# A change to a kernel

A Trainium2 kernel in raw Bass. Each change is traced through the code before it is run; then its result is given, and at the end why.

## The inputs

From the reference program:

~~~python
kernel_name = 'mk_sandwich_d1_jaxref_r8_e04fa8'
_drawn_inputs = setup_inputs
def setup_inputs(seed: int=0):
    np.random.seed(seed)
    _w = jnp.asarray
    def _L0_attn_setup():
        import jax, jax.numpy as jnp
        import numpy as np
        DIM = 256
        HIDDEN = 256
        HEADS = 4
        HD = HIDDEN // HEADS
        EPS = 1e-06
        BATCH = 4
        SEQ = 256
        key = jax.random.key(seed)
        k0, k1, k2, k3 = jax.random.split(key, 4)
        s = 0.02
        x = jax.random.normal(k0, (BATCH, SEQ, DIM), dtype=jnp.float32)
        W_in = jax.random.normal(k1, (HIDDEN, DIM), dtype=jnp.float32) * s
        W_gate = jax.random.normal(k2, (4 * HIDDEN, HIDDEN), dtype=jnp.float32) * s
        b_gate = jnp.zeros((4 * HIDDEN,), dtype=jnp.float32)
        rms_w = jnp.ones((HD,), dtype=jnp.float32)
        W_out = jax.random.normal(k3, (DIM, HIDDEN), dtype=jnp.float32) * s
        return {'x': x, 'W_in': W_in, 'W_gate': W_gate, 'b_gate': b_gate, 'rms_w': rms_w, 'W_out': W_out}
    _L0_attn_in = _L0_attn_setup()
    def _L0_ffn_setup():
        import jax, jax.numpy as jnp
        import numpy as np
        ALPHA = 1.702
        LIMIT = 7.0
        TOP_K = 4
        B, S, H = (1, 128, 256)
        E, D = (16, 256)
        key = jax.random.key(seed)
        ks = jax.random.split(key, 7)
        s = 0.02
        return {'hidden_states': jax.random.normal(ks[0], (B, S, H), dtype=jnp.float32), 'router_weight': jax.random.normal(ks[1], (E, H), dtype=jnp.float32) * s, 'router_bias': jax.random.normal(ks[2], (E,), dtype=jnp.float32) * s, 'gate_up_proj': jax.random.normal(ks[3], (E, H, 2 * D), dtype=jnp.float32) * s, 'gate_up_proj_bias': jax.random.normal(ks[4], (E, 2 * D), dtype=jnp.float32) * s, 'down_proj': jax.random.normal(ks[5], (E, D, H), dtype=jnp.float32) * s, 'down_proj_bias': jax.random.normal(ks[6], (E, H), dtype=jnp.float32) * s}
    _L0_ffn_in = _L0_ffn_setup()
    _d = {'L0_attn_x': _L0_attn_in['x'], 'L0_attn_W_in': _L0_attn_in['W_in'], 'L0_attn_W_gate': _L0_attn_in['W_gate'], 'L0_attn_b_gate': _L0_attn_in['b_gate'], 'L0_attn_rms_w': _L0_attn_in['rms_w'], 'L0_attn_W_out': _L0_attn_in['W_out'], 'L0_ffn_router_weight': _L0_ffn_in['router_weight'], 'L0_ffn_router_bias': _L0_ffn_in['router_bias'], 'L0_ffn_gate_up_proj': _L0_ffn_in['gate_up_proj'], 'L0_ffn_gate_up_proj_bias': _L0_ffn_in['gate_up_proj_bias'], 'L0_ffn_down_proj': _L0_ffn_in['down_proj'], 'L0_ffn_down_proj_bias': _L0_ffn_in['down_proj_bias']}
    _x0 = _d['L0_attn_x']
    _d['L0_attn_x'] = jax.random.normal(jax.random.fold_in(jax.random.key(seed), 1), (16, 256, 256), dtype=_x0.dtype)
    del _x0
    return _d
def setup_inputs(seed=0):
    import zlib
    import numpy as np
    out = dict(_drawn_inputs(seed))
    spreads = {'L0_attn_b_gate': (0.0, 0.1), 'L0_attn_rms_w': (1.0, 0.2)}
    factors = {}
    for name, (base, spread) in spreads.items():
        noise = np.random.default_rng([zlib.crc32(name.encode()), seed]).standard_normal(out[name].shape)
        drawn = base * np.exp(spread * noise) if base else spread * noise
        out[name] = jnp.asarray(drawn.astype(out[name].dtype))
    for name, factor in factors.items():
        out[name] = (out[name] * factor).astype(out[name].dtype)
    return out
~~~

## The kernel

This version passes the check below. Parts that the changes do not touch are left out, as marked.

~~~python
import concourse.bass as bass
from concourse import mybir
from contextlib import ExitStack
import math
import numpy as np
P = 128
BATCH, SEQ, DIM = 16, 256, 256
TOKENS = BATCH * SEQ
HEADS, HD = 4, 64
PAIRS = 2
KT = DIM // P
BLK = 512
BT = BLK // P
NBLK = TOKENS // BLK
NTILE = TOKENS // P
GATES = 4 * DIM
CHUNKS = GATES // P
E, TOPK, FF = 16, 4, 256
# ... lines 19 to 21 left out
ZROWS = TOKENS * TOPK
TILES = -(-(ZROWS + E * (P - 1)) // P)
UN = 8
# ... lines 25 to 28 left out
TURNS = -(-TILES // UN)
TILES = TURNS * UN
HELD = 12
SPARE = TILES - ZROWS // P
# ... lines 33 to 35 left out
LN_EPS, RMS_EPS = 1e-5, 1e-6
MAGIC = float(0x5F3759DF)
SUMS = 2
PART = 1024
PARTS_GU, PARTS_DN = E * KT * 2 * FF // PART, E * KT * DIM // PART
PARTS = PARTS_GU + PARTS_DN
LATE = 6
AHEAD = 3
# ... lines 44 to 46 left out
C_IDENT, C_HALF, C_IOTA, C_BASE, C_DEST, C_SEL = 0, 128, 130, 146, 162, 178
# ... lines 48 to 80 left out
        self.eng, self.sem, self.n, self.turn = eng, sem, 0, 0
# ... lines 82 to 98 left out
def build(nc, x, w_in, w_gate, b_gate, rms_w, w_out, w_router, b_router, w_gu, b_gu, w_dn, b_dn,
# ... lines 100 to 105 left out
    ds = bass.ds
    ctx = ExitStack()
    with ctx:
        def sb(name, shape, dt=f32):
            return ctx.enter_context(nc.sbuf_tensor(name, shape, dt))
        def sem(name):
            return ctx.enter_context(nc.semaphore(name))
        routed = nc.dram_tensor("routed", [PAD0 + SPARE * P, ROW], f32, kind="Internal").ap()
        neg_mem = nc.dram_tensor("neg_mem", [E, 2 * FF], f32, kind="Internal").ap()
        bias_mem = nc.dram_tensor("bias_mem", [E, 2 * FF], f32, kind="Internal").ap()
        routed16 = routed.bitcast(f16)
        pairs = routed.rearrange("r (c two) -> (r c) two", two=2)
        sums = [nc.dram_tensor(f"sums{a}", [TOKENS + (E + SPARE) * P, DIM], f32, kind="Internal").ap() for a in range(SUMS)]
        X = sb("X", [P, NTILE, DIM])
        W = sb("W", [P, (PARTS + AHEAD) * PART])
# ... lines 121 to 126 stand in the diff
        tab_m = sb("tab_m", [1, TILES], i32)
        tab_pad = sb("tab_pad", [1, E], i32)
        small = sb("small", [P, 1024])
        arena = sb("arena", [P, 11552])
        PS = ctx.enter_context(nc.psum_tensor("PS", [P, 8, 512], f32))
        W16 = W[:, :].bitcast(f16)
        KBf = W[:, 0:B_LEN]
        last_rows = w_gu[P - 1:P, :].rearrange("o (e k x) -> o e k x", e=E, k=KT)[:, :, KT - 1, :]
        ident = K[:, C_IDENT:C_IDENT + P]
        triB, oneB = KB[:, B_TRI:B_TRI + P], KB[:, B_ONE:B_ONE + P]
        at = [0]
        def cut(n, parts=P):
            lo = at[0]
            at[0] += n
            assert at[0] <= 11552
            return arena[0:parts, lo:lo + n]
        WcT = cut(KT * GATES).rearrange("p (k g) -> p k g", k=KT)
        WoT = cut(PAIRS * DIM).rearrange("p (k g) -> p k g", k=PAIRS)
        WrT = cut(KT * E).rearrange("p (k g) -> p k g", k=KT)
        xn = cut(BT * DIM).rearrange("p (j d) -> p j d", j=BT)
        xT = cut(KT * BLK).rearrange("p (k t) -> p k t", k=KT)
        stage = at[0]
        g_o = [cut(PAIRS * BLK).rearrange("p (k t) -> p k t", k=PAIRS) for _ in range(2)]
        cell = [cut(PAIRS * BLK).rearrange("p (k t) -> p k t", k=PAIRS) for _ in range(2)]
        WgT = arena[:, stage:stage + KT * GATES].rearrange("p (k g) -> p k g", k=KT)
        WiT = arena[:, stage + KT * GATES:stage + KT * GATES + KT * DIM].rearrange("p (k g) -> p k g", k=KT)
        g_i, g_c, csq, g_f, cn, hT, yn, x2T = [
            W[:, n * PART:(n + 1) * PART].rearrange("p (k t) -> p k t", k=k)
# ... lines 155 to 164 stand in the diff
        at[0] = 0
        xrow = [cut(DIM).bitcast(f16) for _ in range(UN)]
        xq = [cut(DIM).bitcast(f16).rearrange("p (k t) -> p k t", k=2 * KT) for _ in range(NX)]
        meta = [cut(2) for _ in range(MU)]
        identY = cut(P)
        xT16 = PS[:, 3, 0:DIM].bitcast(f16)
        ah, al = [[cut(DIM // 2).bitcast(f16).rearrange("p (k t) -> p k t", k=KT) for _ in range(2)]
                  for _ in range(2)]
        up, glu = [[cut(FF) for _ in range(2)] for _ in range(2)]
        sg, act_ = [[cut(FF) for _ in range(NB)] for _ in range(2)]
# ... lines 175 to 185 stand in the diff
            sat[0] += n
            assert sat[0] <= 1024
            v = small[0:parts, lo:lo + n]
            return v if dt == f32 else v.bitcast(dt)
        bG = tiny(CHUNKS)
        rmsw = tiny(1)
        r_sub = tiny(E)
        mv1 = tiny(NTILE * 2).rearrange("p (j s) -> p j s", s=2)
        r1 = tiny(NTILE)
        nv, na, nb_, ny = tiny(NTILE), tiny(NTILE), tiny(NTILE), tiny(NTILE)
        st2 = tiny(BT * 6).rearrange("p (j s) -> p j s", s=6)
        mv2 = tiny(BT * 2).rearrange("p (j s) -> p j s", s=2)
        mv3 = tiny(BT * 2).rearrange("p (j s) -> p j s", s=2)
        mr1 = tiny(NTILE)
        rs = tiny(BT + BT * HEADS)
        r2, mr2, mr3 = tiny(BT), tiny(BT), tiny(BT)
        rT = tiny(P, parts=BT * HEADS)
        top = tiny(BT * 8).rearrange("p (j s) -> p j s", s=8)
        topi = tiny(BT * 8, u32).rearrange("p (j s) -> p j s", s=8)
        logit = tiny(BT * E).rearrange("p (j s) -> p j s", s=E)
        topf = tiny(BT * TOPK).rearrange("p (j s) -> p j s", s=TOPK)
# ... lines 207 to 212 stand in the diff
        cnt_i = tiny(1, i32, parts=E)
        ssq = tiny(PARTS)
        peak, peak_all, expo = tiny(1), tiny(1), tiny(1, i32)
        w_scale = [tiny(1), tiny(1)]
        gu_one, gu_inv, act_scale, y_inv = tiny(1), tiny(1), tiny(1), tiny(1)
        gu_hi, gu_lo, glu_hi, tanh_scale = tiny(1), tiny(1), tiny(1), tiny(1)
        oh = sb("oh", [P, BT, TOPK, E])
        prod = sb("prod", [P, BT, TOPK, E])
        ident16 = sb("ident16", [P, P], f16)
        slot_e = sb("slot_e", [P, BT, E])
        chosen = sb("chosen", [P, BT, E], bf16)
        before = sb("before", [P, E], bf16)
        mstep = sb("mstep", [P, E])
        ended = xT[0:E, 0, 0:TILES]
        rowf = xT[0:1, 1, 0:TILES]
        erow = xT[0:1, 1, 256:256 + TILES]
        s_const, s_w, s_moe, s_gate = sem("s_const"), sem("s_w"), sem("s_moe"), sem("s_gate")
        s_last = sem("s_last")
        s_late, squared, peak_ready, peak_mm = sem("s_late"), sem("squared"), sem("peak_ready"), sem("peak_mm")
        scale_ready, high_done, low_done = sem("scale_ready"), sem("high_done"), sem("low_done")
        s_x = [sem(f"s_x{b}") for b in range(2)]
# ... lines 234 to 240 stand in the diff
        u_ready = sem("u_ready")
        cell_ready, csq_ready, ms_mm = sem("cell_ready"), sem("csq_ready"), sem("ms_mm")
        rms_ready, rT_mm, rT_ready, rb_mm = sem("rms_ready"), sem("rT_mm"), sem("rT_ready"), sem("rb_mm")
        cn_ready, tanh_ready, h_ready = sem("cn_ready"), sem("tanh_ready"), sem("h_ready")
        y_mm, r2_ready, yn_ready = sem("y_mm"), sem("r2_ready"), sem("yn_ready")
        r1_ready, r3_ready = sem("r1_ready"), sem("r3_ready")
# ... lines 247 to 255 left out
        x_in = [sem(f"x_in{u}") for u in range(UN)]
        x_mm, xq_ready, ident16_ready = sem("x_mm"), sem("xq_ready"), sem("ident16_ready")
        meta_in = [sem(f"meta_in{u}") for u in range(MU)]
        identY_ready = sem("identY_ready")
        gu_mm = sem("gu_mm")
        sg_ready, act_ready = sem("sg_ready"), sem("act_ready")
# ... lines 262 to 273 stand in the diff
        def steps(eng, step, link=None, per=0):
            for s in range(3):
                step(s, s)
# ... lines 277 to 286 left out
        def held(table, top, eng, first, n):
            _, values = nc.values_load_multi_w_load_instructions(
# ... lines 289 to 308 left out
        def _(sp):
# ... lines 310 to 312 left out
            sp.sem_inc(y2_ready, 2)
            def load_x(b):
                sp.dma_start(X[:, BT * b:BT * (b + 1), :], x_v[:, BT * b:BT * (b + 1), :]).then_inc(s_x[b % 2], 16)
# ... lines 316 to 327 left out
            sp.dma_start(brow, b_gu).then_inc(s_w, 16)
            sp.dma_start(nrow, last_rows.rearrange("o e x -> (o e) x")).then_inc(nrow_in, 16)
            sp.dma_start(r_sub, w_router[P - 1:P, KT - 1, :].to_broadcast([P, E])).then_inc(s_w, 16)
# ... lines 331 to 340 stand in the diff
            sp.dma_start(bias_mem, brow).then_inc(bias_out, 16)
            sp.wait_ge(nrow_ready, 1)
            sp.dma_start(neg_mem, nrow).then_inc(nrow_out, 16)
            def load_weights(lo, hi, done):
                w, first = (w_gu, 0) if lo < PARTS_GU else (w_dn, PARTS_GU)
                sp.dma_start(W[:, (lo + AHEAD) * PART:(hi + AHEAD) * PART],
                             w[:, (lo - first) * PART:(hi - first) * PART]).then_inc(done, 16)
# ... lines 348 to 351 left out
            sp.wait_ge(minus_done, 16 * E)
            sp.wait_ge(bias_out, 16)
# ... lines 354 to 365 stand in the diff
            sp.wait_ge(tab_ready, 1)
            pad = K[:, C_PAD - DIM:C_SPARE]
            for e in range(E):
                first = sp.value_load(tab_pad[0:1, e:e + 1], min_val=e * REGION, max_val=e * REGION + TOKENS)
                sp.dma_start(routed[ds(first, P), :], pad).then_inc(pad_sent, 16)
# ... lines 371 to 374 left out
            for j in range(TILES):
                if len(rows_at) == j:
                    rows_at += held(tab_row, PAD0 + (SPARE - 1) * P, mybir.EngineType.SP, j, min(HELD, TILES - j))
                    pairs_at += held(tab_m, (PAD0 + (SPARE - 1) * P) * (ROW // 2) + DIM // 2 + E - 1,
                                     mybir.EngineType.SP, j, min(HELD, TILES - j))
                u = j % UN
                if j >= UN:
                    sp.wait_ge(x_mm, j + 1 - UN)
                sp.dma_start(xrow[u], routed16[ds(rows_at[j], P), 0:2 * DIM]).then_inc(x_in[u], 16)
                if j >= MU:
                    sp.wait_ge(y_sent[u], 16 * (j // UN - 1))
                sp.dma_start(meta[j % MU], pairs[ds(pairs_at[j], P, ROW // 2), :]).then_inc(meta_in[j % MU], 16)
# ... lines 387 to 394 stand in the diff
            mm = nc.tensor.matmul
            pe.wait_ge(s_gate, 16 * 2)
            for n in range(2):
                for m in range(KT):
                    for k in range(KT):
                        last = mm(PS[:, 2 * n + m, :], WiT[:, k, m * P:(m + 1) * P],
                                  WgT[:, k, n * 512:(n + 1) * 512], start=(k == 0), stop=(k == KT - 1))
                    last.then_inc(wc_mm, 1)
            def transposes_x(t):
                pe.wait_ge(xn_ready, t + 1)
                for k in range(KT):
                    for j in range(BT):
                        last = nc.tensor.transpose(PS[:, k, j * P:(j + 1) * P], xn[:, j, k * P:(k + 1) * P], ident)
# ... lines 408 to 424 left out
            def rms_transpose(t):
                pe.wait_ge(rms_ready, t + 1)
                nc.tensor.transpose(PS[0:BT * HEADS, 6, P:2 * P], rs[:, BT:BT + BT * HEADS], ident).then_inc(rT_mm, 1)
# ... lines 428 to 472 left out
            def peaks(which):
                pe.wait_ge(peak_ready, which + 1)
                nc.tensor.transpose(PS[:, 2, which * P:(which + 1) * P], spread[which], ident).then_inc(peak_mm, 1)
            def step(s, s0, i=None):
                new, mid, old = on(s0, 0), on(s0, 1), on(s0, 2)
# ... lines 478 to 507 left out
            mm(PS[0:E, 1, 0:1], before[:, :], KB[:, B_ONE:B_ONE + 1], start=True, stop=True).then_inc(cnt_mm, 1)
            pe.wait_ge(nt_ready, 1)
            mm(PS[0:E, 2, 0:1], K[0:E, C_TRI16:C_TRI16 + E], nt_col, start=True, stop=True).then_inc(end_mm, 1)
            pe.wait_ge(cmp_ready, 1)
            mm(PS[0:1, 3, 0:TILES], K[0:E, C_TRI16 + E - 1:C_TRI16 + E], ended, start=True, stop=True)
            mm(PS[0:1, 4, 0:TILES], dl_col, ended, start=True, stop=True).then_inc(tab_mm, 1)
# ... lines 514 to 516 left out
            def row_transposes(j):
                pe.wait_ge(x_in[j % UN], 16 * (j // UN + 1))
# ... lines 519 to 539 left out
            def down(j, e):
                pe.wait_ge(y2_ready, j + 1)
# ... lines 542 to 545 left out
                for k in range(KT):
                    hi, lo = [w[:, h * PART // 2 + k * DIM:h * PART // 2 + (k + 1) * DIM] for h in range(2)]
                    mm(acc, ah[j % 2][:, k, :], hi, start=(k == 0), stop=False)
                    mm(acc, ah[j % 2][:, k, :], lo, start=False, stop=False)
                    last = mm(acc, al[j % 2][:, k, :], hi, start=False, stop=(k == KT - 1))
                last.then_inc(y2_mm, 1)
            def tile_step(j, new, old):
                if j + 1 < TILES:
                    row_transposes(j + 1)
                if 0 <= j - A_LAG < TILES:
                    act_transposes(j - A_LAG)
                if j >= D_LAG:
                    down(j - D_LAG, old)
                if j < TILES:
                    gate_up(j, new)
            pe.wait_ge(ident16_ready, 1)
# ... lines 562 to 597 stand in the diff
                return nc.scalar.activation(o, i, ACT.Copy, **kw)
            for n in range(2):
                for m in range(KT):
                    act.wait_ge(wc_mm, 2 * n + m + 1)
                    copy(WcT[:, m, n * 512:(n + 1) * 512], PS[:, 2 * n + m, :]).then_inc(wc_copy, 1)
            def evac_x(t):
                for k in range(KT):
                    act.wait_ge(xT_mm, 2 * t + (k + 1))
                    copy(xT[:, k, :], PS[:, k, :]).then_inc(xT_ready, 1)
            def gate_chunk(t, c, s0):
# ... lines 608 to 615 left out
                nc.scalar.activation((g_c, g_i, g_f, g_o[s0 % 2])[kind][:, q, :], PS[:, 2 + c % 2, :],
                                     ACT.Exp if kind == 1 else ACT.Tanh, bias=bG[:, c:c + 1],
                                     scale=1.0 if kind < 2 else 0.5).then_inc(gate_act, 1)
                if c == 5:
                    act.wait_ge(gate_act, 8 * t + 6)
                    copy(g_f, g_f, bias=0.5, scale=0.5).then_inc(f_ready, 1)
            def norm_x(t):
                for j in range(BT):
                    n = ds(BT * t + j, 1)
# ... lines 625 to 632 stand in the diff
                                                ACT.Identity, bias=mr3[:, j:j + 1], scale=rs[:, j:j + 1])
                last.then_inc(x2_ready, 1)
            def row_high(t, par):
                act.wait_ge(x2_ready, t + 1)
                act.wait_ge(rows_free, t + 1)
                copy(rows16[par][:, :, 0:DIM], x2, scale=float(2 ** X_BITS)).then_inc(hi_ready, 1)
            def square(t, par, later):
                act.wait_ge(cell_ready, t + 1)
                if later:
                    act.wait_ge(ms_mm, t)
                nc.scalar.activation(csq, cell[par], ACT.Square).then_inc(csq_ready, 1)
            def rms_row(t):
                act.wait_ge(rT_mm, t + 1)
                copy(rT, PS[0:BT * HEADS, 6, P:2 * P]).then_inc(rT_ready, 1)
            def tanh_c(t):
                act.wait_ge(cn_ready, t + 1)
                nc.scalar.activation(cn, cn, ACT.Tanh, scale=rmsw).then_inc(tanh_ready, 1)
# ... lines 650 to 656 stand in the diff
                last.then_inc(yn_ready, 1)
            def evac_x2(t):
                for k in range(KT):
                    act.wait_ge(x2T_mm, 2 * t + (k + 1))
                    copy(x2T[:, k, :], PS[:, k, :]).then_inc(x2T_ready, 1)
# ... lines 662 to 664 left out
            def squares(c):
                act.wait_ge(squared, c + 1)
                nc.scalar.activation(junk, source(c), ACT.Square, accum_out=ssq[:, ds(c, 1)]).then_inc(squared, 1)
            def high(c, down):
                act.wait_ge(low_done, c + 1)
                hi, lo = halves(c, down)
                nc.scalar.activation(hi, source(c).rearrange("p (e x) -> p e x", e=2 if down else 1), ACT.Copy,
                                     scale=w_scale[down]).then_inc(high_done, 1)
            def step(s, s0, i=None):
                new, mid, old = on(s0, 0), on(s0, 1), on(s0, 2)
# ... lines 675 to 678 left out
                for c in range(CHUNKS):
                    if c == 4 and old:
                        evac_x2(s - 2)
                    if c == 4 and mid:
                        tanh_c(s - 1)
                    if c == 0 and mid:
# ... lines 685 to 699 stand in the diff
                        norm_x(s + 1)
# ... lines 701 to 713 stand in the diff
                    if c == 5 and s0 == NBLK + 1:
                        for part in range(6, EARLY_SPLIT):
                            high(part, 0)
# ... lines 717 to 740 left out
            def evac_row(j):
# ... lines 742 to 744 left out
                copy(xq[j % NX].rearrange("p k t -> p (k t)"), xT16).then_inc(xq_ready, 1)
            def tile_step(j):
                if j + 1 < TILES:
                    evac_row(j + 1)
                if 0 <= j - A_LAG < TILES:
                    t = j - A_LAG
                    act.wait_ge(aT_mm, t + 1)
                    copy(ah[t % 2], PS[:, 4 + t % 2, 0:FF].rearrange("p (k t) -> p k t", k=KT),
                         scale=act_scale).then_inc(ah_ready, 1)
                if j >= D_LAG:
                    t = j - D_LAG
                    u = t % UN
                    act.wait_ge(meta_in[t % MU], 16 * (t // MU + 1))
                    if t >= UN:
                        act.wait_ge(y_sent[u], 16 * (t // UN))
                    act.wait_ge(y2_mm, t + 1)
                    copy(yb[u], PS[:, 6 + t % 2, 0:DIM], scale=wgt[t % MU]).then_inc(y2_ready, 1)
                if j < TILES:
                    act.wait_ge(gu_mm, j + 1)
# ... lines 764 to 805 stand in the diff
                pool.wait_ge(s, n)
                if not isinstance(n, int):
                    pool.nop(nofuse=True)
            def scatter(t):
# ... lines 810 to 812 left out
                pool.wait_ge(lo_ready, t + 1)
# ... lines 814 to 825 left out
            for e in range(E):
                pool.dma_start(W[:, (e + AHEAD) * PART:(e + AHEAD + 1) * PART].rearrange("p (k x) -> p k x", k=KT),
                               neg_mem[e:e + 1, :].unsqueeze(1).to_broadcast([P, KT, 2 * FF]),
                               accum_op=ALU.add).then_inc(minus_done, 16)
            for t in range(NBLK):
                scatter(t)
            for j in range(TILES):
                u = j % UN
                pool.wait_ge(meta_in[j % MU], 16 * (j // MU + 1))
                if j == 0:
                    pool.wait_ge(zero_sent, 16 * SUMS)
                pool.wait_ge(y2_ready, j + 3)
                if j >= SUMS:
# ... lines 839 to 844 stand in the diff
            L = Link(dve, v_link)
            def newton(w, o, last=None):
                a, b, y, s = na[:, 0:w], nb_[:, 0:w], ny[:, 0:w], nv[:, 0:w]
                L(v.tensor_scalar(a.bitcast(i32), s.bitcast(i32), 1, None, ALU.logical_shift_right))
                L(v.tensor_scalar(y.bitcast(i32), a.bitcast(i32), -1.0, MAGIC, ALU.mult, ALU.add))
                for n in range(3):
                    L(v.tensor_tensor(a, y, y, ALU.mult))
                    L(v.scalar_tensor_tensor(b, a, -0.5, s, ALU.mult, ALU.mult))
                    (last if last and n == 2 else L)(
# ... lines 854 to 859 stand in the diff
                L(last, True)
                for j in range(BT):
                    last = v.bn_aggr(mv2[:, j, :], st2[:, j, :])
                L(last)
                L(v.tensor_copy(mv1[:, ds(place, BT), :], mv2))
            def norms_x(lo, hi):
                L(v.tensor_scalar(nv[:, 0:hi - lo], mv1[:, lo:hi, 1], LN_EPS, None, ALU.add))
                newton(hi - lo, r1[:, lo:hi])
                v.scalar_tensor_tensor(mr1[:, lo:hi], mv1[:, lo:hi, 0], -1.0, r1[:, lo:hi], ALU.mult,
                                       ALU.mult).then_inc(r1_ready, 1)
# ... lines 870 to 873 left out
            v.tensor_scalar(bG[:, 4:8], bG[:, 4:8], 0.5, None, ALU.mult).then_inc(half_b, 1)
            v.tensor_tensor(WrT[:, 0, :], WrT[:, 0, :], r_sub, ALU.subtract).then_inc(wr_ready, 1)
            v.tensor_tensor(WrT[0:P - 1, 1, :], WrT[0:P - 1, 1, :], r_sub[0:P - 1, :], ALU.subtract).then_inc(wr_ready, 1)
            v.tensor_scalar(brow[:, FF:2 * FF], brow[:, FF:2 * FF], 1.0, None, ALU.add).then_inc(brow_ready, 1)
            dve.wait_ge(nrow_in, 16)
            v.tensor_scalar(nrow, nrow, -1.0, None, ALU.mult).then_inc(nrow_ready, 1)
            dve.wait_ge(s_const, 32)
            v.tensor_copy(ident16[:, :], ident).then_inc(ident16_ready, 1)
# ... lines 882 to 893 left out
            def scan(t, par):
# ... lines 895 to 898 left out
                for q in range(PAIRS):
                    for b in range(BLK // SEQ):
                        w = slice(b * SEQ, (b + 1) * SEQ)
                        last = v.tensor_tensor_scan(cell[par][:, q, w], g_f[:, q, w], g_i[:, q, w], 0.0,
                                                    ALU.mult, ALU.add)
                last.then_inc(cell_ready, 1)
            def stats(src, mv, eps):
                dve.nop(nofuse=True)
                for j in range(BT):
                    last = v.bn_stats(st2[:, j, :], src(j))
                L(last, True)
                for j in range(BT):
                    last = v.bn_aggr(mv[:, j, :], st2[:, j, :])
                L(last)
                L(v.tensor_scalar(nv[:, 0:BT], mv[:, :, 1], eps, None, ALU.add))
            def residual(t):
# ... lines 915 to 921 stand in the diff
                    L(v.memset(nv[:, 0:BT], 1.0))
                if mid:
                    dve.wait_ge(ms_mm, t + 1)
                    L(v.tensor_scalar(nv[:, BT:BT + BT * HEADS], PS[:, 6, 0:BT * HEADS], 1.0 / HD, RMS_EPS,
                                      ALU.mult, ALU.add))
# ... lines 927 to 929 left out
                    newton(BT + BT * HEADS, rs, done)
                else:
                    newton(BT, rs[:, 0:BT])
                if old:
                    v.scalar_tensor_tensor(mr3, mv3[:, :, 0], -1.0, rs[:, 0:BT], ALU.mult, ALU.mult).then_inc(r3_ready, 1)
# ... lines 935 to 937 left out
            def y_norm(done=r2_ready):
                a, b, y, x = na[:, 0:BT], nb_[:, 0:BT], ny[:, 0:BT], nv[:, 0:BT]
                n = L.send(v.tensor_scalar(a.bitcast(i32), x.bitcast(i32), 1, None, ALU.logical_shift_right))
                yield
                L.wait(n)
                n = L.send(v.tensor_scalar(y.bitcast(i32), a.bitcast(i32), -1.0, MAGIC, ALU.mult, ALU.add))
                for turn in range(3):
                    yield
                    L.wait(n)
                    n = L.send(v.tensor_tensor(a, y, y, ALU.mult))
                    yield
                    L.wait(n)
                    n = L.send(v.scalar_tensor_tensor(b, a, -0.5, x, ALU.mult, ALU.mult))
                    yield
                    L.wait(n)
                    n = L.send(v.scalar_tensor_tensor(r2 if turn == 2 else y, b, 1.5, y, ALU.add, ALU.mult))
                yield
                L.wait(n)
                v.scalar_tensor_tensor(mr2, mv2[:, :, 0], -1.0, r2, ALU.mult, ALU.mult).then_inc(done, 1)
            def scale_cell(t, par):
                dve.wait_ge(rb_mm, t + 1)
                v.tensor_tensor(cn, cell[par], PS[:, 4:6, :], ALU.mult).then_inc(cn_ready, 1)
            def hidden(t, par):
                dve.wait_ge(tanh_ready, t + 1)
                v.scalar_tensor_tensor(hT, g_o[par], 1.0, cn, ALU.add, ALU.mult).then_inc(h_ready, 1)
            JK = [P, BT, TOPK, E]
            def choose(t, par):
# ... lines 965 to 977 left out
                with nc.allow_low_precision("counts up to four are exact in bfloat16"):
                    v.tensor_reduce(chosen[:, :, :], oh[:, :, :, :].rearrange("p j k e -> p j e k"), AX,
                                    ALU.add).then_inc(chosen_ready, 1)
            def row_low(t, par):
                dve.wait_ge(hi_ready, t + 1)
                v.scalar_tensor_tensor(rows16[par][:, :, DIM:2 * DIM], x2, float(2 ** X_BITS),
                                       rows16[par][:, :, 0:DIM], ALU.mult, ALU.subtract).then_inc(lo_ready, 1)
            def row_tails(t, par):
# ... lines 986 to 988 left out
                def total(o):
                    return L.send(v.tensor_reduce(o, prod[:, :, :, :].rearrange("p j k e -> p j e k"), AX, ALU.add))
# ... lines 991 to 1013 left out
            def slots(t, par):
# ... lines 1015 to 1022 left out
                v.tensor_tensor(before[:, :], before[:, :], mstep[:, :], ALU.add).then_inc(before_ready, 1)
# ... lines 1024 to 1029 left out
            def scales(which):
# ... lines 1031 to 1033 left out
                v.tensor_copy(spread[which], peak.to_broadcast([P, P])).then_inc(peak_ready, 1)
# ... lines 1035 to 1052 left out
                else:
                    power(w_scale[1], -1, 205)
                    L(power(y_inv, 1, 49 - A_BITS))
                    v.tensor_scalar(identY, ident, y_inv, None, ALU.mult).then_inc(identY_ready, 1)
                dve.sem_inc(scale_ready, 1)
            def low(c, down):
# ... lines 1059 to 1061 left out
                v.scalar_tensor_tensor(lo, source(c).rearrange("p (e x) -> p e x", e=2 if down else 1), w_scale[down],
                                       hi, ALU.mult, ALU.subtract).then_inc(low_done, 1)
            def step(s, s0, i=None):
                mid, old = on(s0, 1), on(s0, 2)
                pm, po = (s0 - 1) % 2, s0 % 2
# ... lines 1067 to 1074 left out
                if on(s0, 3):
                    list(row_tails(s - 3, pm))
# ... lines 1077 to 1083 left out
                if mid:
                    scale_cell(s - 1, pm)
                    if on(s0, 3):
                        slots(s - 3, pm)
# ... lines 1088 to 1094 stand in the diff
                if mid:
# ... lines 1096 to 1101 stand in the diff
                    list(row_tails(s - 2, po))
                    slots(s - 2, po)
            steps(dve, step, L, PER_TURN)
            dve.wait_ge(cnt_mm, 1)
            L(v.tensor_tensor(tab_pad[:, :], PS[0:1, 0, 0:E], K[0:1, C_BASE:C_BASE + E], ALU.add))
            L(v.tensor_scalar(cnt_i, PS[0:E, 1, 0:1], float(P - 1), None, ALU.add))
            L(v.tensor_scalar(cnt_i, cnt_i, 7, None, ALU.logical_shift_right))
            L(v.tensor_copy(nt_col, cnt_i))
            v.tensor_scalar(dl_col, nt_col, -float(P), float(REGION), ALU.mult, ALU.add).then_inc(nt_ready, 1)
# ... lines 1111 to 1113 left out
            v.tensor_scalar(ended, K[0:E, C_TILE:C_TILE + TILES], end_col, None, ALU.is_ge).then_inc(cmp_ready, 1)
# ... lines 1115 to 1123 left out
            v.scalar_tensor_tensor(tab_m[:, :], rowf, float(ROW // 2), erow, ALU.mult, ALU.add).then_inc(tab_ready, 1)
# ... lines 1125 to 1130 left out
            def a_low(j):
                dve.wait_ge(ah_ready, j + 1)
                v.scalar_tensor_tensor(al[j % 2], PS[:, 4 + j % 2, 0:FF].rearrange("p (k t) -> p k t", k=KT),
                                       act_scale, ah[j % 2], ALU.mult, ALU.subtract).then_inc(al_ready, 1)
            def tile_step(j):
                if 0 <= j - A_LAG < TILES:
                    a_low(j - A_LAG)
                if j < TILES:
                    b = j % NB
                    acc = PS[:, j % 3, :]
                    dve.wait_ge(sg_ready, j + 1)
                    L.send(v.tensor_scalar(up[j % 2], acc[:, FF:2 * FF], gu_hi, gu_lo, ALU.min, ALU.max))
# ... lines 1143 to 1171 stand in the diff
    a = {n: np.asarray(inputs[n]) for n in inputs}
    def tiles_of(w):
        return np.ascontiguousarray(w.reshape(-1, P, w.shape[-1]).transpose(1, 0, 2))
    order = (3, 0, 1, 2)
    wg = a["L0_attn_W_gate"].reshape(PAIRS, 2, 4, HD, DIM)[:, :, order].transpose(2, 0, 1, 3, 4).reshape(GATES, DIM)
    bg = a["L0_attn_b_gate"].reshape(PAIRS, 2, 4, HD)[:, :, order].transpose(2, 0, 1, 3).reshape(CHUNKS, P)
    gu = a["L0_ffn_gate_up_proj"].reshape(E, KT, P, FF, 2).transpose(2, 0, 1, 4, 3)
    dn = a["L0_ffn_down_proj"].reshape(E, KT, P, DIM).transpose(2, 0, 1, 3)
    cst, cstb = constants()
    arrays = {
        "x": np.ascontiguousarray(a["L0_attn_x"].reshape(TOKENS, DIM)),
# ... lines 1183 to 1203 left out
~~~

## The check

Each version is built for the chip and then run in the instruction-level simulator with its race detector on. The run must end, and the outputs must be finite and agree with the reference within bounds. A version can fail by a data race, a semaphore race, a deadlock, NaN or inf, wrong values, a read of memory that it has not written, or a refusal by the build. The simulator fills memory that was never written with NaN and refuses most reads of bytes that still belong to an earlier tile.

## Change 1, to the kernel above

~~~diff
--- before.py
+++ after.py
@@ -121,6 +121,7 @@
         K = sb("K", [P, C_LEN])
         KB = sb("KB", [P, B_LEN], bf16)
         Wd = sb("Wd", [P, NTILE, E])
+        x2_own = sb("x2_own", [P, PART])
         Bdn = sb("Bdn", [E, DIM])
         tab_row = sb("tab_row", [1, TILES], i32)
         tab_e = sb("tab_e", [1, TILES], i32)
@@ -155,10 +156,10 @@
             for n, k in zip((0, 1, *range(PARTS + AHEAD - LATE, PARTS + AHEAD)), (PAIRS,) * 6 + (BT, KT))]
         spread = [arena[:, stage - KT * BLK - BT * DIM + 2 * FF + n * P:
                         stage - KT * BLK - BT * DIM + 2 * FF + (n + 1) * P] for n in range(2)]
-        x2 = yn
+        x2 = x2_own[:, :].rearrange("p (j d) -> p j d", j=BT)
         brow = arena[0:E, stage + 4 * PART:stage + 4 * PART + 2 * FF]
         nrow = arena[0:E, stage + 5 * PART:stage + 5 * PART + 2 * FF]
-        zero = arena[:, stage + 5 * PART + 2 * FF:stage + 5 * PART + 2 * FF + DIM]
+        zero = W[:, 2 * PART:2 * PART + DIM]
         junk = cut(PART // 2).bitcast(bf16)
         rows = [cut(BT * ROW).rearrange("p (j d) -> p j d", j=BT) for _ in range(2)]
         rows16 = [r.bitcast(f16) for r in rows]
@@ -175,11 +176,8 @@
         yb = [cut(DIM) for _ in range(UN)]
         dst = [m[:, 0:1].bitcast(u32) for m in meta]
         wgt = [m[:, 1:2] for m in meta]
-        zz, yz = [[W[:, n * PART:(n + 1) * PART].rearrange("p (u d) -> p u d", u=BT) for n in (m, m + 1)]
-                  for m in (SUMS * NBLK, SUMS * NBLK + 2)]
-        sT = [cut(BT * P, E) for _ in range(2)]
-        ws = [cut(BT * E).rearrange("p (j e) -> p j e", j=BT) for _ in range(2)]
-        zin = [W[:, n * PART:(n + 1) * PART].rearrange("p (u d) -> p u d", u=BT) for n in range(SUMS * NBLK)]
+        sT = [W[0:E, (NBLK * PART + g * BLK):(NBLK * PART + (g + 1) * BLK)] for g in range(NBLK)]
+        z = [W[:, n * PART:(n + 1) * PART].rearrange("p (u d) -> p u d", u=BT) for n in range(NBLK)]
         sat = [0]
         def tiny(n, dt=f32, parts=P):
             lo = sat[0]
@@ -207,6 +205,9 @@
         wexp = tiny(BT * TOPK).rearrange("p (j s) -> p j s", s=TOPK)
         wsum = tiny(BT)
         dest = tiny(BT)
+        st4 = tiny(2 * BT * 6).rearrange("p (j s) -> p j s", s=6)
+        mv4 = tiny(2 * BT * 2).rearrange("p (j s) -> p j s", s=2)
+        r4, mr4 = [[tiny(2 * BT) for _ in range(2)] for _ in range(2)]
         slotf = tiny(BT * TOPK).rearrange("p (j s) -> p j s", s=TOPK)
         slot = [tiny(BT * TOPK, i32) for _ in range(2)]
         nt_col, dl_col, end_col = [tiny(1, parts=E) for _ in range(3)]
@@ -234,7 +235,7 @@
         nrow_in, nrow_ready, nrow_out, minus_done = sem("nrow_in"), sem("nrow_ready"), sem("nrow_out"), sem("minus_done")
         bias_in, bias_out, brow_ready = sem("bias_in"), sem("bias_out"), sem("brow_ready")
         s_down, wr_ready = sem("s_down"), sem("wr_ready")
-        hi_ready, lo_ready = sem("hi_ready"), sem("lo_ready")
+        hi_ready, lo_ready, one_ready = sem("hi_ready"), sem("lo_ready"), sem("one_ready")
         wc_mm, wc_copy, half_b, kb_ready = sem("wc_mm"), sem("wc_copy"), sem("half_b"), sem("kb_ready")
         xn_ready, xT_mm, xT_ready = sem("xn_ready"), sem("xT_mm"), sem("xT_ready")
         gate_mm, gate_act, f_ready = sem("gate_mm"), sem("gate_act"), sem("f_ready")
@@ -262,12 +263,12 @@
         aT_mm, ah_ready, al_ready, y2_mm = sem("aT_mm"), sem("ah_ready"), sem("al_ready"), sem("y2_mm")
         y2_ready = sem("y2_ready")
         y_sent = [sem(f"y_sent{u}") for u in range(UN)]
-        z_in = [sem(f"z_in{n}") for n in range(SUMS * NBLK)]
-        zero_ready, zero_sent = sem("zero_ready"), sem("zero_sent")
-        zz_ready, z_mm = sem("zz_ready"), sem("z_mm")
+        z_in = [sem(f"z_in{n}") for n in range(NBLK)]
+        z2_in = [sem(f"z2_in{n}") for n in range(NBLK)]
+        zero_ready, zero_sent, x1_sent = sem("zero_ready"), sem("zero_sent"), sem("x1_sent")
         sT_mm, sT_ready = sem("sT_mm"), sem("sT_ready")
-        rz_ready, yz_ready, yo_ready = sem("rz_ready"), sem("yz_ready"), sem("yo_ready")
-        out_sent, ws_ready, bias_mm = sem("out_sent"), sem("ws_ready"), sem("bias_mm")
+        bias_mm, t_ready, rz_ready, yz_ready = sem("bias_mm"), sem("t_ready"), sem("rz_ready"), sem("yz_ready")
+        out_sent = sem("out_sent")
         block = ctx.enter_context(nc.Block())
         x_v = x.rearrange("(n p) d -> p n d", p=P)
         out_v = out.rearrange("(n p) d -> p n d", p=P)
@@ -331,10 +332,6 @@
             for b in range(2, NBLK):
                 sp.wait_ge(s_x[b % 2], 16 * (b // 2))
                 load_x(b)
-            sp.wait_ge(zero_ready, 1)
-            for a in range(SUMS):
-                sp.dma_start(sums[a][0:TOKENS, :].rearrange("(n p) d -> p n d", p=P),
-                             zero.unsqueeze(1).to_broadcast([P, NTILE, DIM])).then_inc(zero_sent, 16)
             sp.dma_start(Bdn[:, :], b_dn).then_inc(s_moe, 16)
             sp.wait_ge(kb_ready, 1)
             sp.wait_ge(brow_ready, 1)
@@ -354,12 +351,23 @@
             sp.dma_start(W[P - 1:P, AHEAD * PART:(AHEAD + PARTS_GU) * PART]
                          .rearrange("o (e k x) -> o e k x", e=E, k=KT)[:, :, KT - 1, :],
                          bias_mem.rearrange("(o e) x -> o e x", o=1)).then_inc(bias_in, 16)
+            sp.wait_ge(zero_ready, 1)
+            for a in range(SUMS):
+                sp.dma_start(sums[a][0:TOKENS, :].rearrange("(n p) d -> p n d", p=P),
+                             zero.unsqueeze(1).to_broadcast([P, NTILE, DIM])).then_inc(zero_sent, 16)
             spare = routed[PAD0:PAD0 + SPARE * P, :].rearrange("(k p) d -> p k d", p=P)
             sp.dma_start(spare[:, :, 0:ROW - 2], K[:, C_PAD - DIM:C_SPARE - 2].unsqueeze(1).to_broadcast([P, SPARE, ROW - 2])).then_inc(pad_sent, 16)
             sp.dma_start(spare[:, :, ROW - 2:ROW], K[:, C_SPARE:C_TILE].rearrange("p (k d) -> p k d", d=2)).then_inc(pad_sent, 16)
+            def store_x1(t):
+                sp.wait_ge(r3_ready, t + 1)
+                sp.dma_start(out_v[:, BT * t:BT * (t + 1), :], X[:, BT * t:BT * (t + 1), :]).then_inc(x1_sent, 16)
+            for t in range(NBLK - 2):
+                store_x1(t)
             sp.wait_ge(y_mm, NBLK)
             for c in range(PARTS - LATE, PARTS - 2, 2):
                 load_weights(c, c + 2, s_late)
+            store_x1(NBLK - 2)
+            store_x1(NBLK - 1)
             sp.wait_ge(log_mm, NBLK)
             sp.wait_ge(lo_ready, NBLK)
             load_weights(PARTS - 2, PARTS, s_last)
@@ -387,8 +395,7 @@
             for u in range(UN):
                 sp.wait_ge(y_sent[u], 16 * TURNS)
             for g in range(NBLK):
-                for a in range(SUMS):
-                    sp.dma_start(zin[SUMS * g + a], sums[a][BLK * g:BLK * (g + 1), :].rearrange("(u p) d -> p u d", p=P)).then_inc(z_in[SUMS * g + a], 16)
+                sp.dma_start(z[g], sums[0][BLK * g:BLK * (g + 1), :].rearrange("(u p) d -> p u d", p=P)).then_inc(z_in[g], 16)
             sp.wait_ge(out_sent, 16 * NBLK)
         @block.tensor
         def _(pe):
@@ -562,36 +569,26 @@
             row_transposes(0)
             tiles(tile_step, mybir.EngineType.PE)
             def transpose_weights(g):
-                pe.wait_ge(ws_ready, g + 1)
                 if g >= 2:
                     pe.wait_ge(sT_ready, g - 1)
                 for u in range(BT):
-                    last = nc.tensor.transpose(PS[0:E, g % 2, u * P:(u + 1) * P], ws[g % 2][:, u, :], ident)
+                    last = nc.tensor.transpose(PS[0:E, 6 + g % 2, u * P:(u + 1) * P], Wd[:, BT * g + u, :], ident)
                 last.then_inc(sT_mm, 1)
             def biases(g):
                 pe.wait_ge(sT_ready, g + 1)
                 if g >= 3:
-                    pe.wait_ge(yz_ready, g - 2)
+                    pe.wait_ge(t_ready, g - 2)
                 for u in range(BT):
-                    last = mm(PS[:, 2 + 2 * (g % 3) + u // 2, (u % 2) * DIM:(u % 2 + 1) * DIM],
-                              sT[g % 2][:, u * P:(u + 1) * P], Bdn[:, :], start=(u % 2 == 0), stop=False)
+                    last = mm(PS[:, 2 * (g % 3) + u // 2, (u % 2) * DIM:(u % 2 + 1) * DIM],
+                              sT[g][:, u * P:(u + 1) * P], Bdn[:, :], start=True, stop=True)
                 last.then_inc(bias_mm, 1)
-            def add_sums(g):
-                pe.wait_ge(zz_ready, g + 1)
-                for h in range(2):
-                    last = mm(PS[:, 2 + 2 * (g % 3) + h, :], identY, zz[g % 2][:, 2 * h:2 * h + 2, :].rearrange("p u d -> p (u d)"),
-                              start=False, stop=True)
-                last.then_inc(z_mm, 1)
-            pe.wait_ge(identY_ready, 1)
+            pe.wait_ge(y2_ready, TILES + 2)
             transpose_weights(0)
             transpose_weights(1)
-            biases(0)
             for g in range(NBLK):
+                biases(g)
                 if g + 2 < NBLK:
                     transpose_weights(g + 2)
-                if g + 1 < NBLK:
-                    biases(g + 1)
-                add_sums(g)
         @block.scalar
         def _(act):
             def copy(o, i, **kw):
@@ -625,8 +622,10 @@
                     last = nc.scalar.activation(xn[:, j, :], X[:, n, :].rearrange("p n d -> p (n d)"), ACT.Identity,
                                                 bias=mr1[:, n], scale=r1[:, n])
                 last.then_inc(xn_ready, 1)
-            def norm_x1(t):
+            def norm_x1(t, later):
                 act.wait_ge(r3_ready, t + 1)
+                if later:
+                    act.wait_ge(lo_ready, t)
                 for j in range(BT):
                     last = nc.scalar.activation(x2[:, j, 0:DIM - 1],
                                                 X[:, ds(BT * t + j, 1), 0:DIM - 1].rearrange("p n d -> p (n d)"),
@@ -650,7 +649,7 @@
             def norm_y(t, later):
                 act.wait_ge(r2_ready, t + 1)
                 if later:
-                    act.wait_ge(lo_ready, t)
+                    act.wait_ge(r3_ready, t)
                 for j in range(BT):
                     last = nc.scalar.activation(yn[:, j, :], PS[:, 4 + j // 2, (j % 2) * DIM:(j % 2 + 1) * DIM],
                                                 ACT.Identity, bias=mr2[:, j:j + 1], scale=r2[:, j:j + 1])
@@ -685,15 +684,16 @@
                         square(s - 1, (s0 - 1) % 2, s0 > 1)
                     if c == CHUNKS - 1 and s0 == NBLK:
                         act.wait_ge(scale_ready, 1)
+                        act.wait_ge(zero_sent, 16 * SUMS)
                         for part in range(4):
                             high(part, 0)
-                    if c == CHUNKS - 1 and mid:
-                        norm_y(s - 1, s0 > 1)
                     if c == CHUNKS - 1 and on(s0, -1):
                         act.wait_ge(gate_mm, 8 * s + 8)
                         evac_x(s + 1)
                     if new:
                         gate_chunk(s, c, s0)
+                    if c == CHUNKS - 1 and mid:
+                        norm_y(s - 1, s0 > 1)
                     if c == 1 and on(s0, -1):
                         if s0 < 2:
                             act.wait_ge(r1_ready, s0 + 2)
@@ -701,13 +701,12 @@
                     if c == 3 and mid:
                         rms_row(s - 1)
                     if c == 3 and old:
-                        norm_x1(s - 2)
+                        norm_x1(s - 2, s0 > 2)
                     if c == 4 and s0 == NBLK + 1:
                         for part in (4, 5):
                             high(part, 0)
                     if c == 5 and old:
                         if s0 == 2:
-                            act.wait_ge(zero_sent, 16 * SUMS)
                             act.wait_ge(bias_in, 16)
                         row_high(s - 2, s0 % 2)
                         weights_exp(s - 2)
@@ -764,42 +763,22 @@
                     nc.scalar.activation(sg[j % NB], PS[:, j % 3, 0:FF], ACT.Tanh, scale=tanh_scale).then_inc(sg_ready, 1)
             evac_row(0)
             tiles(tile_step)
-            def store(g):
-                act.wait_ge(yo_ready, g + 1)
-                act.dma_start(out_v[:, ds(BT * g, BT), :], X[:, ds(BT * g, BT), :]).then_inc(out_sent, 16)
-            def stage_weights(g):
-                if g >= 2:
-                    act.wait_ge(sT_mm, g - 1)
-                copy(ws[g % 2], Wd[:, BT * g:BT * (g + 1), :]).then_inc(ws_ready, 1)
             def evac_weights(g):
                 act.wait_ge(sT_mm, g + 1)
-                if g >= 2:
-                    act.wait_ge(bias_mm, g - 1)
-                copy(sT[g % 2], PS[0:E, g % 2, :]).then_inc(sT_ready, 1)
+                copy(sT[g], PS[0:E, 6 + g % 2, :]).then_inc(sT_ready, 1)
             def norm_z(g):
-                act.wait_ge(rz_ready, g + 1)
-                if g >= 2:
-                    act.wait_ge(yo_ready, g - 1)
+                act.wait_ge(rz_ready, g // 2 + 1)
+                n, m = (g // 2) % 2, (g % 2) * BT
                 for u in range(BT):
-                    last = nc.scalar.activation(
-                        yz[g % 2][:, u, :], PS[:, 2 + 2 * (g % 3) + u // 2, (u % 2) * DIM:(u % 2 + 1) * DIM],
-                        ACT.Identity, bias=mr2[:, u:u + 1], scale=r2[:, u:u + 1])
+                    last = nc.scalar.activation(z[g][:, u, :], z[g][:, u, :], ACT.Identity,
+                                                bias=mr4[n][:, m + u:m + u + 1], scale=r4[n][:, m + u:m + u + 1])
                 last.then_inc(yz_ready, 1)
-            for g in range(2):
-                stage_weights(g)
-            for g in range(2):
+            for g in range(4):
                 evac_weights(g)
-            for g in range(2, 4):
-                stage_weights(g)
             for g in range(NBLK):
                 norm_z(g)
-                if g + 2 < NBLK:
-                    evac_weights(g + 2)
                 if g + 4 < NBLK:
-                    stage_weights(g + 4)
-                if g >= 1:
-                    store(g - 1)
-            store(NBLK - 1)
+                    evac_weights(g + 4)
         @block.gpsimd
         def _(pool):
             def wait(s, n):
@@ -839,6 +818,16 @@
                     pool.wait_ge(y_sent[(j - SUMS) % UN], 16 * ((j - SUMS) // UN + 1))
                 pool.indirect_dma_start(sums[j % SUMS], bass.IndirectOffsetOnAxis(ap=dst[j % MU], axis=0),
                                         yb[u], None, compute_op=ALU.add).then_inc(y_sent[u], 16)
+            for u in range(UN):
+                pool.wait_ge(y_sent[u], 16 * TURNS)
+            for g in range(NBLK):
+                pool.wait_ge(z_in[g], 16)
+                pool.dma_start(z[g], sums[1][BLK * g:BLK * (g + 1), :].rearrange("(u p) d -> p u d", p=P),
+                               accum_op=ALU.add).then_inc(z2_in[g], 16)
+            pool.wait_ge(x1_sent, 16 * NBLK)
+            for g in range(NBLK):
+                pool.wait_ge(yz_ready, g + 1)
+                pool.dma_start(out_v[:, BT * g:BT * (g + 1), :], z[g], accum_op=ALU.add).then_inc(out_sent, 16)
         @block.vector
         def _(dve):
             v = nc.vector
@@ -854,6 +843,7 @@
                         v.scalar_tensor_tensor(y if n < 2 else o, b, 1.5, y, ALU.add, ALU.mult))
             v.memset(zero, 0.0).then_inc(zero_ready, 1)
             v.memset(before[:, :], 0.0).then_inc(before_ready, 1)
+            v.memset(x2[:, :, DIM - 1:DIM], 1.0).then_inc(one_ready, 1)
             def stats_x(place):
                 for j in range(BT):
                     last = v.bn_stats(st2[:, j, :], X[:, ds(place + j, 1), :].rearrange("p n d -> p (n d)"))
@@ -915,7 +905,6 @@
                 Xb = X[:, ds(BT * t, BT), :]
                 dve.wait_ge(yn_ready, t + 1)
                 L(v.tensor_tensor(Xb, Xb, yn, ALU.add))
-                v.memset(x2[:, :, DIM - 1:DIM], 1.0)
                 stats(lambda j: X[:, ds(BT * t + j, 1), :].rearrange("p n d -> p (n d)"), mv3, LN_EPS)
             def block_norms(t, mid, old):
                 if not old:
@@ -1088,7 +1077,6 @@
                     hidden(s - 1, pm)
                 if old:
                     choose(s - 2, po)
-                    row_low(s - 2, po)
                 if s0 == NBLK:
                     for c in range(2):
                         low(c, 0)
@@ -1096,6 +1084,8 @@
                     y_stats(s - 1)
                 if mid:
                     list(y_norm())
+                if old:
+                    row_low(s - 2, po)
                 if s0 == NBLK:
                     low(2, 0)
                 if s0 == NBLK + 1:
@@ -1143,29 +1133,31 @@
                     L(v.scalar_tensor_tensor(glu[j % 2], sg[b], 1.0, acc[:, 0:FF], ALU.add, ALU.mult))
                     v.scalar_tensor_tensor(act_[b], glu[j % 2], glu_hi, up[j % 2], ALU.min, ALU.mult).then_inc(act_ready, 1)
             tiles(tile_step)
-            def sum_two(g):
-                for a in range(SUMS):
-                    dve.wait_ge(z_in[SUMS * g + a], 16)
-                if g >= 2:
-                    dve.wait_ge(z_mm, g - 1)
-                v.tensor_tensor(zz[g % 2], zin[SUMS * g], zin[SUMS * g + 1], ALU.add).then_inc(zz_ready, 1)
-            def add_z(g):
-                dve.wait_ge(yz_ready, g + 1)
-                Xb = X[:, BT * g:BT * (g + 1), :]
-                v.tensor_tensor(Xb, Xb, yz[g % 2], ALU.add).then_inc(yo_ready, 1)
-            for g in range(2):
-                sum_two(g)
-            for g in range(NBLK):
-                dve.wait_ge(z_mm, g + 1)
-                if g >= 1:
-                    dve.wait_ge(yz_ready, g)
-                stats(lambda j: PS[:, 2 + 2 * (g % 3) + j // 2, (j % 2) * DIM:(j % 2 + 1) * DIM], mv2, LN_EPS)
-                list(y_norm(rz_ready))
-                if g + 2 < NBLK:
-                    sum_two(g + 2)
-                if g >= 1:
-                    add_z(g - 1)
-            add_z(NBLK - 1)
+            def total(g):
+                dve.wait_ge(z_in[g], 16)
+                dve.wait_ge(z2_in[g], 16)
+                dve.wait_ge(bias_mm, g + 1)
+                return v.scalar_tensor_tensor(z[g].rearrange("p u d -> p (u d)"), z[g].rearrange("p u d -> p (u d)"), y_inv,
+                                              PS[:, 2 * (g % 3):2 * (g % 3) + 2, :].rearrange("p b x -> p (b x)"),
+                                              ALU.mult, ALU.add).then_inc(t_ready, 1)
+            def two_groups(p):
+                for h in range(2):
+                    total(2 * p + h)
+                dve.wait_ge(t_ready, 2 * p + 2)
+                for h in range(2):
+                    for u in range(BT):
+                        last = v.bn_stats(st4[:, BT * h + u, :], z[2 * p + h][:, u, :])
+                L(last)
+                for u in range(2 * BT):
+                    last = v.bn_aggr(mv4[:, u, :], st4[:, u, :])
+                L(last)
+                L(v.tensor_scalar(nv[:, 0:2 * BT], mv4[:, :, 1], LN_EPS, None, ALU.add))
+                if p >= 2:
+                    dve.wait_ge(yz_ready, 2 * p - 2)
+                newton(2 * BT, r4[p % 2])
+                v.scalar_tensor_tensor(mr4[p % 2], mv4[:, :, 0], -1.0, r4[p % 2], ALU.mult, ALU.mult).then_inc(rz_ready, 1)
+            for p in range(NBLK // 2):
+                two_groups(p)
 def kernel(**inputs):
     import concourse.bacc as bacc
     from concourse.bass_utils import run_bass_kernel_spmd
~~~

### Trace

1. The hunks, in order.
- `x2_own` is added to SBUF, 4096 bytes per partition. `x2` leaves `yn` for it, and `zero` moves from the arena to W slot 2.
- `zz, yz, sT, ws, zin` go. `sT[g]` is now W slots 8 to 11, and `z[g]` is slots 0 to 7.
- Tiny tiles `st4, mv4, r4, mr4` arrive.
- Semaphores `one_ready, z2_in, x1_sent, t_ready` come in; `zz_ready, z_mm, yo_ready, ws_ready` go.
- SP: the zero stores move later, `store_x1` is new, and only `sums[0]` is loaded at the end.
- PE tail: transposes in banks 6 and 7, biases in banks 0 to 5, no `add_sums`.
- ACT: waits of `norm_x1` and `norm_y` change, `norm_y` moves after gate chunk 7, `zero_sent` is awaited later, and the tail is new.
- Pool: accumulating loads of `sums[1]` and accumulating stores to `out`.
- DVE: one memset of the x2 column, `row_low` moved, new tail.

2. Space. `small`: the tiles through `topf` take 625 words, `wexp, wsum, dest` take 24, the new ones 48+16+16+16 = 96, and the rest 89. That is 834, below 1024. The arena loses cuts. For SBUF, PARTS = 16+8 = 24, so W is 27·4096 = 110592 bytes, X 32768, arena 46208, small 4096: 193664 in all. TILES = 144, so the tables take 1792. Wd 2048, `x2_own` 4096, Bdn 1024, oh and prod 2048, and ident16, slot_e, chosen, before, mstep 736 bring 205408. The Trainium skill's SBUF page gives about 208 KiB usable, which leaves about 7,400 for K and KB. `C_LEN` and `B_LEN` are in left-out lines, so the sum cannot be completed. This stays a residual risk.

3. Is W slot 2 free for `zero`? Slots are named g_i = 0, g_c = 1, and csq, g_f, cn, hT, yn, x2T = 21 to 26. `load_weights` writes from slot `lo + AHEAD`, at least 3, and the pool's negation also starts at slot 3. The first ones to overwrite slot 2 should be the `high` calls at `s0 == NBLK` (the body of `halves` is left out), and `act.wait_ge(zero_sent, 16 * SUMS)` now stands before them. `KBf = W[:, 0:B_LEN]` would meet slot 2 only with B_LEN above 2048; the printed B_TRI and B_ONE parts are 128-column slices. The old wait at `s0 == 2` guarded the arena rows, where `zero` no longer lies; `bias_in` still guards brow and nrow there.

4. Does the later zero store starve anyone? SP reaches it after `minus_done` and `bias_out`, which do not need it. Its consumers are ACT at step 8 and the pool's tile 0, which waits `zero_sent` 32. Closed.

5. Who writes column 255 of x2? `v.memset(x2[:, :, DIM - 1:DIM], 1.0)` runs once before the steps. `norm_x1` writes only `0:DIM - 1`, and nothing else now owns the buffer. Nobody waits on `one_ready`. Readers come after `x2_ready`, which follows `r3_ready`, incremented by a much later DVE instruction. The skill's PSUM page states VectorE's queue is strict FIFO, and many `L` waits on DVE intervene. Closed for ACT and PE.

6. Reuse of x2. `norm_x1(1)` at step 3 waits `lo_ready` 1, which follows `row_low(0)`. The PE transposes of block 0 finished before `evac_x2(0)` at step 2, on the same ACT. `row_high(0)` precedes `hi_ready`, hence `lo_ready`. A middle trip, t = 4 at step 6, waits 4, and `row_low(3)` runs in DVE step 5. The last, t = 7 at step 9, waits 7, and `row_low(6)` is in step 8. No wait points forward. The first, t = 0, needs none.

7. Reuse of yn. `norm_y(t)` waits `r3_ready` t. Step 2, t = 1: `residual(0)` is complete before the first r3 increment. Step 8, t = 7: 7 increments, already met by `norm_x1(6)`. The late load into slots 25 and 26 still waits `log_mm` and `lo_ready` 8.

8. `norm_y` after `evac_x(s+1)` and chunk 7: can PE be held? `evac_x` needs `xT_mm`, and the x transposes wait `xn_ready` and free banks 0 and 1. PE's order inside its step is partly left out. Bank 4/5 rewriting for the next block depends on `rT_ready`, issued by ACT in the next step, after `norm_y`. No printed cycle.

9. `row_low` after `y_norm` in step 8: low(0) and low(1) pair with ACT's `high` calls at c = 7, and `row_high(6)` was at c = 5. `row_low(6)` needs only `hi_ready` 7. `row_low` carries no `L`, and the removed memset had none, so the link count per turn is unchanged.

10. SP stores. `store_x1(0..5)` wait r3 1 to 6, then the late loads follow `y_mm` 8, then r3 7 and 8. Could the last load be held in a cycle? r3 8 comes from DVE step 9, whose `residual(7)` needs `yn_ready` 8 only, and `lo_ready` 8 already implied it. X is not rewritten afterwards, since the old `add_z` is gone.

11. PE tail start. `pe.wait_ge(y2_ready, TILES + 2)` is 146: SP gives 2 and ACT 144. All bank 6/7 reads by ACT are done, and so are the readers of banks 0 to 5, since each tile's y2 depends on its act and transposes. Wd is written well before the dispatch. `sT` overwrites slots 8 to 11 only after that count, when the expert matmuls have ended.

12. Tail by hand. PE: transposes 0 and 1 in banks 6, 7. `biases(0)` needs sT_ready 1; transpose 2 needs 1; `biases(1)` needs 2; transpose 3 needs 2. ACT evacuates 0 to 3 without another wait. DVE p = 0 needs bias_mm 2, and gives t_ready 2 and rz_ready 1. `biases(3)` reuses banks 0 and 1 after t_ready 1. ACT: `norm_z(0)`, evac 4, `norm_z(1)`, evac 5. p = 1 needs bias_mm 4, available. p = 2 needs bias_mm 6, hence sT_ready 6, after `norm_z(1)`, which needs only rz 1; its yz wait is 2. p = 3 needs sT_ready 8, after `norm_z(3)`, rz 2, and yz 4. No cycle.

13. Bank collisions: `total(g)` reads banks 2(g%3) and the next one; PE may write only the other two pairs until t_ready. ACT reads 6 or 7 after `sT_mm`, and transpose g waits sT_ready g−1 for the same bank. Each bias matmul has start and stop true; the second half's start clears bits, not data, and nothing accumulates. Closed.

14. Arithmetic and operands. Formerly PSUM held bias plus y_inv·(sum); now `z * y_inv + PS` is the same. The instruction has one PSUM input, and z, y_inv are SBUF at partition 0. `dve.wait_ge(t_ready, 2 * p + 2)` separates total from bn_stats. r4 and mr4 alternate by p, and yz_ready 2p−2 covers both groups of p−2. `norm_z` index m+u reaches 7 of 8.

15. DMAs. `z[g]` loads follow all `y_sent`, so slots 0 to 7 are idle. The pool accumulates after `z_in[g]`, and DVE waits both. The out accumulate waits x1_sent 128, the full total of eight stores, and `yz_ready`. Both accumulating DMAs are issued from GpSimd, as the skill's DMA page demands. SP waits out_sent 128.

16. Weighing. No printed line gives a race, cycle or wrong value. The riskiest new access is the accumulate into `out`, closed by `pool.wait_ge(x1_sent, 16 * NBLK)` with `yz_ready`; next is x2 reuse, closed by `lo_ready`. What remains open is the SBUF total with unprinted constants. The forecast is a pass.

Verdict before the run: it passes the check (chance of passing: 77 in 100).

### Result

The version passed the check.

## Why change 1 passed

A near version failed with a data race:

~~~text
PsumBankConflict: PSUM bank conflict (core 0): PE WRITE(PS) and the earlier Activation READ(PS) both use PSUM bank 6, partitions 0-31, and nothing orders them: the earlier instruction is Activation instruction #867 and engine PE is only synchronized with Activation instructions through #866.
Prior Instruction I-17068 : ACT Activation wait:S[y2_mm]>=143 out=[dt.float32@arena_set+7584:[[11552, 128], [1, 256]]] in=[dt.float32@PS_set+3072:[[4096, 128], [1, 256]], 0, dt.float32@arena_set+2845:[[11552, 128], [1, 1]], 0] func=ActivationFunctionType.Copy  update:S[y2_ready]++1
[cut]
~~~

From that version to this one:

~~~diff
--- before.py
+++ after.py
@@ -583,5 +583,5 @@
                               sT[g][:, u * P:(u + 1) * P], Bdn[:, :], start=True, stop=True)
                 last.then_inc(bias_mm, 1)
-            pe.wait_ge(identY_ready, 1)
+            pe.wait_ge(y2_ready, TILES + 2)
             transpose_weights(0)
             transpose_weights(1)
~~~

The riskiest place is the start of the PE tail. `transpose_weights(0)` and `(1)` now write `PS[0:E, 6 + g % 2, ...]`, the banks from which ACT takes its last expert results with `copy(yb[u], PS[:, 6 + t % 2, 0:DIM], ...)`. The old tail's transposes wrote banks 0 and 1 (its bias matmuls did reach banks 6 and 7), and its removed `pe.wait_ge(ws_ready, g + 1)` also placed PE behind ACT copies issued after the tile loop.

`pe.wait_ge(y2_ready, TILES + 2)` asks for 146: 2 from `sp.sem_inc(y2_ready, 2)` and 144 from ACT, so every read of banks 6 and 7 is finished.

The near version had `pe.wait_ge(identY_ready, 1)`, a DVE event that says nothing about ACT's copies in the tile loop. Its last wait on `y2_ready` was `pe.wait_ge(y2_ready, j + 1)` in `down(143)`: 144, or 142 ACT copies, t = 0 to 141. The message names the next copy: `wait:S[y2_mm]>=143` is t = 142, input `PS_set+3072` = 6·512, bank 6. The PE write is unnamed, likely the first of `transpose_weights(0)`, whose 16 partitions lie in 0-31.

The deciding rule, in the message and in the Trainium skill's PSUM page: two engines may not touch one bank and quadrant unordered. The page gives `PSUM_COLLISION` on the chip; not run there.

The trace in hindsight. The forecast was right. Step 11 decided it: it counted 146 as 2 from SP plus 144 from ACT and concluded that the reads of banks 6 and 7 are over, which is the order that the near version lacked. The closing step ranked the accumulate into `out` and the reuse of x2 as riskier, though both are closed by the lines it quoted.



Steps 2, 3 and 8 rested partly on left-out lines: `C_LEN` and `B_LEN`, the body of `halves`, and PE's order inside a step. The result settles them for the build and simulator: the SBUF total fits, slot 2 raised no race and no cycle arose.

To carry over. When a tail phase is moved to PSUM banks that another engine was still reading in the loop before, count the semaphore up to that engine's last read, preloaded increments included, and check that the entry wait reaches that count; a wait on some other engine's event that does not follow that read does not order it.
